# A change to a kernel

A Trainium2 kernel in Tile for eight cores. Each change is traced through the code before it is run; then its result is given, and at the end why.

## The reference

~~~python
import numpy as np
import jax
import jax.numpy as jnp
def _softmax(x, axis=-1):
    return jax.nn.softmax(x, axis=axis)
def _gelu(x):
    return jax.nn.gelu(x, approximate=True)
def _silu(x):
    return jax.nn.silu(x)
def _sigmoid(x):
    return jax.nn.sigmoid(x)
def _layernorm(x, axis=-1, eps=1e-05):
    m = jnp.mean(x, axis=axis, keepdims=True)
    v = jnp.var(x, axis=axis, keepdims=True)
    return (x - m) / jnp.sqrt(v + eps)
def _scatter_add(tgt, idx, src, axis=0):
    return tgt.at[idx].add(src)
def _segment_sum(src, seg, n):
    return jax.ops.segment_sum(src, seg, n)
kernel_name = 'mk_seq_preln_d1_jaxref_r8_2a67a3'
def setup_float32(seed: int=0):
    np.random.seed(seed)
    _w = jnp.asarray
    def _L0_attn_setup():
        import jax, jax.numpy as jnp
        import numpy as np
        EMBED_DIM = 128
        NUM_HEADS = 16
        HEAD_DIM = EMBED_DIM // NUM_HEADS
        NUM_DECAYS = 2
        BATCH = 2
        SEQ = 256
        W_SCALE = 0.02
        key = jax.random.key(0)
        ks = jax.random.split(key, 12)
        d = EMBED_DIM
        inp = {'x': jax.random.normal(ks[0], (BATCH, SEQ, d), dtype=jnp.float32), 'Wq': jax.random.normal(ks[1], (d, d), dtype=jnp.float32) * W_SCALE, 'bq': jnp.zeros((d,), dtype=jnp.float32), 'Wk': jax.random.normal(ks[2], (d, d), dtype=jnp.float32) * W_SCALE, 'bk': jnp.zeros((d,), dtype=jnp.float32), 'Wv': jax.random.normal(ks[3], (d, d), dtype=jnp.float32) * W_SCALE, 'bv': jnp.zeros((d,), dtype=jnp.float32), 'Wo': jax.random.normal(ks[4], (d, d), dtype=jnp.float32) * W_SCALE, 'bo': jnp.zeros((d,), dtype=jnp.float32), 'decay_params': jax.random.uniform(ks[5], (NUM_HEADS, NUM_DECAYS), dtype=jnp.float32), 'mix_weights': jax.random.normal(ks[6], (NUM_HEADS, NUM_DECAYS), dtype=jnp.float32)}
        return inp
    _L0_attn_in = _L0_attn_setup()
    def _L0_ffn_setup():
        import jax, jax.numpy as jnp
        import numpy as np
        TOP_P = 0.8
        B, T, H, F, E = (2, 256, 128, 512, 8)
        key = jax.random.key(0)
        k0, k1, k2, k3 = jax.random.split(key, 4)
        x = jax.random.normal(k0, (B, T, H), jnp.float32)
        Wr = jax.random.normal(k1, (H, E), jnp.float32) * 0.02
        br = jnp.zeros((E,), jnp.float32)
        W1 = jax.random.normal(k2, (E, H, F), jnp.float32) * 0.02
        b1 = jnp.zeros((E, F), jnp.float32)
        W2 = jax.random.normal(k3, (E, F, H), jnp.float32) * 0.02
        b2 = jnp.zeros((E, H), jnp.float32)
        return {'x': x, 'Wr': Wr, 'br': br, 'W1': W1, 'b1': b1, 'W2': W2, 'b2': b2}
    _L0_ffn_in = _L0_ffn_setup()
    _d = {'L0_attn_x': _L0_attn_in['x'], 'L0_attn_Wq': _L0_attn_in['Wq'], 'L0_attn_bq': _L0_attn_in['bq'], 'L0_attn_Wk': _L0_attn_in['Wk'], 'L0_attn_bk': _L0_attn_in['bk'], 'L0_attn_Wv': _L0_attn_in['Wv'], 'L0_attn_bv': _L0_attn_in['bv'], 'L0_attn_Wo': _L0_attn_in['Wo'], 'L0_attn_bo': _L0_attn_in['bo'], 'L0_attn_decay_params': _L0_attn_in['decay_params'], 'L0_attn_mix_weights': _L0_attn_in['mix_weights'], 'L0_ffn_Wr': _L0_ffn_in['Wr'], 'L0_ffn_br': _L0_ffn_in['br'], 'L0_ffn_W1': _L0_ffn_in['W1'], 'L0_ffn_b1': _L0_ffn_in['b1'], 'L0_ffn_W2': _L0_ffn_in['W2'], 'L0_ffn_b2': _L0_ffn_in['b2']}
    _x0 = _d['L0_attn_x']
    _d['L0_attn_x'] = jax.random.normal(jax.random.fold_in(jax.random.key(0), 1), (1, 2048, 128), dtype=_x0.dtype)
    del _x0
    return _d
def reference_float32(L0_attn_x, L0_attn_Wq, L0_attn_bq, L0_attn_Wk, L0_attn_bk, L0_attn_Wv, L0_attn_bv, L0_attn_Wo, L0_attn_bo, L0_attn_decay_params, L0_attn_mix_weights, L0_ffn_Wr, L0_ffn_br, L0_ffn_W1, L0_ffn_b1, L0_ffn_W2, L0_ffn_b2):
    def _L0_attn_ref(x, Wq, bq, Wk, bk, Wv, bv, Wo, bo, decay_params, mix_weights):
        import jax, jax.numpy as jnp
        import numpy as np
        EMBED_DIM = 128
        NUM_HEADS = 16
        HEAD_DIM = EMBED_DIM // NUM_HEADS
        NUM_DECAYS = 2
        BATCH = 2
        SEQ = 256
        W_SCALE = 0.02
        B, S, _ = x.shape
        H, D = (NUM_HEADS, HEAD_DIM)
        def proj(W, b):
            return (jnp.einsum('bse,fe->bsf', x, W) + b).reshape(B, S, H, D).transpose(0, 2, 1, 3)
        q = proj(Wq, bq)
        k = proj(Wk, bk)
        v = proj(Wv, bv)
        attn_scores = jnp.einsum('bhqd,bhkd->bhqk', q, k) / jnp.sqrt(jnp.float32(D))
        t = jnp.arange(S, dtype=jnp.float32)
        time_diffs = jnp.abs(t[:, None] - t[None, :])
        dp = jnp.clip(decay_params, 0.01, 0.9999)
        decay_masks = dp[:, :, None, None] ** time_diffs[None, None, :, :]
        mix = jax.nn.softmax(mix_weights, axis=-1)
        decay_mask = jnp.einsum('hnqk,hn->hqk', decay_masks, mix)
        attn_scores = attn_scores * decay_mask[None]
        attn_probs = jax.nn.softmax(attn_scores, axis=-1)
        out = jnp.einsum('bhqk,bhkd->bhqd', attn_probs, v)
        out = out.transpose(0, 2, 1, 3).reshape(B, S, H * D)
        return jnp.einsum('bse,fe->bsf', out, Wo) + bo
    def _L0_ffn_ref(x, Wr, br, W1, b1, W2, b2):
        import jax, jax.numpy as jnp
        import numpy as np
        TOP_P = 0.8
        B, T, H, F, E = (2, 256, 128, 512, 8)
        probs = jax.nn.softmax(x @ Wr + br, axis=-1)
        sorted_idx = jnp.argsort(-probs, axis=-1)
        sorted_probs = jnp.take_along_axis(probs, sorted_idx, axis=-1)
        cum = jnp.cumsum(sorted_probs, axis=-1)
        mask = cum < TOP_P
        mask = mask.at[..., 0].set(True)
        inv = jnp.argsort(sorted_idx, axis=-1)
        keep = jnp.take_along_axis(mask, inv, axis=-1)
        gate = probs * keep
        h = jax.nn.relu(jnp.einsum('bth,ehf->betf', x, W1) + b1[None, :, None, :])
        y = jnp.einsum('betf,efh->beth', h, W2) + b2[None, :, None, :]
        return jnp.einsum('bte,beth->bth', gate, y)
    x = L0_attn_x
    x = x + _L0_attn_ref(_layernorm(x, axis=-1), L0_attn_Wq, L0_attn_bq, L0_attn_Wk, L0_attn_bk, L0_attn_Wv, L0_attn_bv, L0_attn_Wo, L0_attn_bo, L0_attn_decay_params, L0_attn_mix_weights)
    x = x + _L0_ffn_ref(_layernorm(x, axis=-1), L0_ffn_Wr, L0_ffn_br, L0_ffn_W1, L0_ffn_b1, L0_ffn_W2, L0_ffn_b2)
    return x
_drawn_inputs = setup_float32
def setup_float32(seed=0):
    import zlib
    import numpy as np
    out = dict(_drawn_inputs(seed))
    spreads = {'L0_attn_bq': (0.0, 0.8),
     'L0_attn_bk': (0.0, 0.8),
     'L0_attn_bv': (0.0, 0.378),
     'L0_attn_bo': (0.0, 0.1),
     'L0_ffn_br': (0.0, 0.389),
     'L0_ffn_b1': (0.0, 0.8),
     'L0_ffn_b2': (0.0, 0.268)}
    factors = {'L0_attn_Wq': 8.0,
     'L0_attn_Wk': 8.0,
     'L0_attn_Wv': 8.0,
     'L0_attn_decay_params': 8.0,
     'L0_attn_mix_weights': 8.0,
     'L0_ffn_W1': 2.807}
    for name, (base, spread) in spreads.items():
        noise = np.random.default_rng([zlib.crc32(name.encode()), seed]).standard_normal(out[name].shape)
        drawn = base * np.exp(spread * noise) if base else spread * noise
        out[name] = jnp.asarray(drawn.astype(out[name].dtype))
    for name, factor in factors.items():
        out[name] = (out[name] * factor).astype(out[name].dtype)
    return out
def setup_inputs():
    return {k: jnp.asarray(v).astype(jnp.bfloat16) for k, v in setup_float32(0).items()}
def reference(**inputs):
    out = reference_float32(**{k: v.astype(jnp.float32) for k, v in inputs.items()})
    return jax.tree.map(lambda v: v.astype(jnp.bfloat16), out)
~~~

## The kernel

This version passes the check below. Parts that the changes do not touch are left out, as marked.

~~~python
import numpy as np
import ml_dtypes
import concourse.bass as bass
from concourse import mybir
from concourse.bass_isa import ReduceOp
DT = mybir.dt
BF = DT.bfloat16
F32 = DT.float32
ALU = mybir.AluOpType
AF = mybir.ActivationFunctionType
AX = mybir.AxisListType
ET = mybir.EngineType
PSUM = bass.MemoryType.PSUM
S, E, H, D, NX, FF = 2048, 128, 16, 8, 8, 512
P = 128
RS8 = float(1.0 / np.sqrt(8.0))
JUNK = 0
LO, HI = 1e-27, 1e36
SHIFT = -40.0
def input_shard_spec():
    return {}
def _head(T, g, hh):
    return 2 * (4 * T + g) + hh
def _constants():
    perm = np.zeros((P, 2, P), np.float32)
    hs = np.zeros((32, 2, 2, P), np.float32)
    hmask = np.zeros((P, 2), np.float32)
    hd0 = np.zeros((P, 2, H), np.float32)
    for row in range(P):
        g, hh, n, d = row // 32, (row // 16) % 2, (row // 8) % 2, row % 8
        hmask[row, hh] = 1
        for T in range(2):
            h = _head(T, g, hh)
            perm[h * D + d, T, row] = 1
            hs[h * 2 + n, T, 0, row] = 1
            hs[h * 2 + 1 - n, T, 1, row] = 1
            if d == 0:
                hd0[row, T, h] = 1
    ident = np.eye(P, dtype=np.float32)
    le = np.zeros((P, NX, NX), np.float32)
    for e in range(NX):
        le[:, e, e + 1 :] = 1e-37
    odd = (np.arange(P) % 2).astype(np.float32)[:, None]
    id8 = np.broadcast_to(np.eye(NX, dtype=np.float32), (P, NX, NX))
    c1 = np.concatenate(
        [ident, perm.reshape(P, -1), hmask, hd0.reshape(P, -1), le.reshape(P, -1), id8.reshape(P, -1), odd], axis=1
    )
    sel = np.zeros((P, 2, 2, P), np.float32)
    for T in range(2):
        for hh in range(2):
            for g in range(4):
                for d in range(D):
                    sel[_head(T, g, hh) * D + d, T, hh, 32 * g + 8 * hh + d] = 1
    sel = np.concatenate([sel.reshape(P, -1), ident - 1.0 / P], axis=1)
    et = np.zeros((8, 8), np.float32)
    for pid in range(8):
        for r in range(1, 8):
            et[pid, r] = 256 * (7 - r) if pid + r >= 8 else 256 * (r - 1)
    return hs.reshape(32, -1).astype(ml_dtypes.bfloat16), c1.astype(ml_dtypes.bfloat16), sel.astype(ml_dtypes.bfloat16), et
def kernel(tc, ins, outs):
    nc = tc.nc
    x = ins["L0_attn_x"][0]
    out = outs[0][0]
    hsnp, c1np, selnp, etnp = _constants()
    hsd = nc.inline_tensor(hsnp, name="hsd")
    c1d = nc.inline_tensor(c1np, name="c1d")
    seld = nc.inline_tensor(selnp, name="seld")
    etd = nc.inline_tensor(etnp, name="etd")
    mscr = nc.dram_tensor("mscr", [H, 256], BF, kind="Internal")
    with (
        tc.sbuf_pool(name="c", bufs=1) as cp,
        tc.sbuf_pool(name="w", bufs=2) as wp,
        tc.sbuf_pool(name="pp", bufs=10) as pp,
        tc.tile_pool(name="ps_s", bufs=3, space=PSUM) as pss,
        tc.tile_pool(name="ps_a", bufs=1, space=PSUM) as psa,
        tc.tile_pool(name="ps_m", bufs=1, space=PSUM) as psm,
    ):
        _body(tc, nc, ins, x, out, hsd, c1d, seld, etd, mscr, cp, wp, pp, pss, psa, psm)
def _body(tc, nc, ins, x, out, hsd, c1d, seld, etd, mscr, cp, wp, pp, pss, psa, psm):
    nvec, nact, npe, npool, nsp = nc.vector, nc.scalar, nc.tensor, nc.gpsimd, nc.sync
    WARM = 0
    def ps_tile(shape, dt=F32, name="pm", warm=0):
        warm = warm and WARM
        if not warm:
            return psm.tile(shape, dt, name=name, tag="pm")
        t = psm.tile([P, 512], F32, name=name, tag="pm")
        keep_warm(t, warm)
        n = int(np.prod(shape[1:]))
        v = t[: shape[0], 0:n]
        if len(shape) == 3:
            v = v.rearrange("p (a b) -> p a b", a=shape[1])
        return v
    def keep_warm(t, k, n=512):
        for _ in range(k):
            npe.matmul(t[:, 0:n], junk[:, 0:P], junk[:, 0:n], start=True, stop=True)
    def add_zeros(t, k):
        for _ in range(k):
            npe.matmul(t, junk[:, 0:P], junk[:], start=False, stop=False, skip_group_check=True)
    def sp_tile(name="sp"):
        return pss.tile([P, 2, 512], F32, name=name, tag="sp")
    pro = tc.manual_schedule(engines={ET.PE, ET.Activation, ET.DVE})
    pro.__enter__()
    junk = cp.tile([P, 512], BF, name="junk")
    nvec.memset(junk[:], 0.0)
    spid = nsp.partition_id()
    vpid = nvec.partition_id()
    side = [nvec.snap(((vpid + r) & 8) >> 3) for r in range(8)]
    xr = [cp.tile([P, 2, E], BF, name=f"x{r}") for r in range(8)]
    def load_x(r):
        b = nsp.snap(((spid + r) & 7) * 256) if r else nsp.snap(spid * 256)
        nsp.dma_start(out=xr[r][:], in_=x[bass.ds(b, 256), :].rearrange("(t p) e -> p t e", p=P))
    NC1 = c1d.shape[1]
    c1 = cp.tile([P, NC1], BF, name="c1")
    dpm = cp.tile([32, 2], BF, name="dpm")
    hs = cp.tile([32, 4, P], BF, name="hs_sel")
    brb = cp.tile([P, 2], BF, name="brb")
    et = cp.tile([P, 8], F32, name="et")
    wnat = cp.tile([P, 4, E], BF, name="wnat")
    bcol = cp.tile([P, 1], BF, name="bcol")
    nact.dma_start(out=c1[:], in_=c1d[:, :])
    nact.dma_start(out=hs[:], in_=hsd[:, :].rearrange("p (a b) -> p a b", a=4))
    nact.dma_start(out=dpm[:, 0:1], in_=ins["L0_attn_decay_params"].rearrange("h n -> (h n)").unsqueeze(1))
    nact.dma_start(out=dpm[:, 1:2], in_=ins["L0_attn_mix_weights"].rearrange("h n -> (h n)").unsqueeze(1))
    nact.preload_act_table_set("natural_log_exp_and_others")
    load_x(0)
    npool.dma_start(out=wnat[:, 1, :], in_=ins["L0_attn_Wq"][:, :])
    npool.dma_start(out=wnat[:, 0, :], in_=ins["L0_attn_Wk"][:, :])
    load_x(1)
    npool.dma_start(out=brb[:, 1:2], in_=ins["L0_attn_bk"][:].unsqueeze(1))
    npool.dma_start(out=brb[:, 0:1], in_=ins["L0_attn_bq"][:].unsqueeze(1))
    load_x(2)
    nsp.dma_start(out=wnat[:, 2, :], in_=ins["L0_attn_Wv"][:, :])
    nsp.dma_start(out=et[:], in_=etd[bass.ds(spid, 1), :].to_broadcast([P, 8]))
    for r in range(3, 8):
        load_x(r)
    nsp.dma_start(out=wnat[:, 3, :], in_=ins["L0_attn_Wo"][:, :])
    nsp.dma_start(out=bcol[:, 0:1], in_=ins["L0_attn_bv"][:].unsqueeze(1))
    selc = cp.tile([P, 5 * P], BF, name="sel")
    sel = selc[:, 0 : 4 * P].rearrange("p (a b c) -> p a b c", a=2, b=2)
    center = selc[:, 4 * P : 5 * P]
    w1 = cp.tile([P, NX, FF], BF, name="w1")
    w2 = cp.tile([P, NX, 4, E], BF, name="w2")
    wr = cp.tile([P, NX], BF, name="wr")
    brow = cp.tile([1, E + NX], BF, name="brow")
    b1n = cp.tile([32, P], BF, name="b1n")
    b2n = cp.tile([NX, E], BF, name="b2n")
    b1bc = cp.tile([P, NX * FF], BF, name="b1bc")
    nsp.dma_start(out=selc[:], in_=seld[:, :])
    nsp.dma_start(out=brow[:, 0:E], in_=ins["L0_attn_bo"][:].unsqueeze(0))
    nsp.dma_start(out=brow[:, E : E + NX], in_=ins["L0_ffn_br"][:].unsqueeze(0))
    nsp.dma_start(out=b1n[:], in_=ins["L0_ffn_b1"].rearrange("e (c p) -> (e c) p", p=P))
    nsp.dma_start(out=b2n[:], in_=ins["L0_ffn_b2"][:, :])
    nsp.dma_start(out=wr[:], in_=ins["L0_ffn_Wr"][:, :])
    nsp.dma_start(out=w1[:], in_=ins["L0_ffn_W1"].rearrange("e h f -> h e f"))
    nsp.dma_start(out=b1bc[:], in_=ins["L0_ffn_b1"].rearrange("e f -> (e f)").unsqueeze(0).to_broadcast([P, NX * FF]))
    nsp.dma_start(out=w2[:], in_=ins["L0_ffn_W2"].rearrange("e (c p) h -> p e c h", p=P))
    o = 0
    def cslice(n):
        nonlocal o
        r = c1[:, o : o + n]
        o += n
        return r
    ident = cslice(P)
    c_perm = cslice(2 * P)
    c_hmask = cslice(2)
    c_hd0, c_le, c_id8 = cslice(2 * H), cslice(64), cslice(64)
    c_oddb = cslice(1)
    eps = cp.tile([P, 1], F32, name="eps")
    nvec.memset(eps[:], 1e-5)
    mhalf = cp.tile([P, 2], F32, name="mhalf")
    nvec.memset(mhalf[:], -0.5)
    onesc = cp.tile([P, 1], BF, name="onesc")
    nvec.memset(onesc[:], 1.0)
    mean = cp.tile([P, P], BF, name="mean")
    npool.memset(mean[:], 1.0 / P)
    ones1 = cp.tile([1, P], BF, name="ones1")
    nvec.memset(ones1[:], 1.0)
    it = cp.tile([P, 2, 258], F32, name="it")
    npool.iota(it[:, 0, :], pattern=[[1, 258]], base=0, channel_multiplier=0, allow_small_or_imprecise_dtypes=True)
    npool.iota(it[:, 1, :], pattern=[[-1, 258]], base=257, channel_multiplier=0, allow_small_or_imprecise_dtypes=True)
    def ln_stats(nt, tiles, tag, act=False):
        st = wp.tile([P, nt, 6], F32, name="bst", tag="bst" + tag, bufs=4)
        mv = wp.tile([P, nt, 2], F32, name="bmv", tag="bmv" + tag, bufs=4)
        rs = wp.tile([P, nt], F32, name="rs", tag="rs" + tag, bufs=4)
        for i, t in enumerate(tiles):
            nvec.bn_stats(out=st[:, i, :], in_=t)
        for i in range(nt):
            nvec.bn_aggr(out=mv[:, i, :], in_=st[:, i, :])
        if act:
            nact.activation(rs[:], mv[:, :, 1], AF.Ln, bias=eps[:])
            nact.activation(rs[:], rs[:], AF.Exp, scale=-0.5)
        else:
            npool.tensor_scalar(out=rs[:], in0=mv[:, :, 1], scalar1=1e-5, scalar2=None, op0=ALU.add)
            npool.tensor_tensor(out=rs[:], in0=rs[:], in1=mhalf[:, 0:nt], op=ALU.pow)
        return mv, rs
    XN, XT, KT, VT = {}, {}, {}, {}
    pos1, pos2 = {}, {}
    def at(d, n, f):
        d.setdefault(n, []).append(f)
    HALF = {3: 1, 4: 3, 5: 4}
    def prep_ln(r, fast):
        MV[r] = ln_stats(2, [xr[r][:, i, :] for i in range(2)], "1", act=fast)
        prep_norm(r, npool, (0,) if r in HALF else (0, 1))
        if r in HALF:
            at(pos2, HALF[r], lambda: prep_norm(r, nvec, (1,)))
    MV = {}
    def prep_norm(r, eng, part=(0, 1)):
        mv, rs = MV[r]
        xn = XN[r] if r in XN else wp.tile([P, 2, E], BF, name="xn", bufs=4)
        for i in part:
            eng.tensor_scalar(
                out=xn[:, i, :], in0=xr[r][:, i, :], scalar1=mv[:, i, 0:1], scalar2=rs[:, i : i + 1],
                op0=ALU.subtract, op1=ALU.mult,
            )
        XN[r] = xn
    def prep_xt(*rs, act=False):
        xT = cp.tile([P, 256 * len(rs)], BF, name=f"xT{rs[0]}")
        pt = ps_tile([P, 2 * len(rs), P], BF)
        for j, r in enumerate(rs):
            for i in range(2):
                npe.transpose(pt[:, 2 * j + i, :], XN[r][:, i, :], ident)
            XT[r] = xT[:, 256 * j : 256 * j + 256]
        if act:
            nact.activation(xT[:], pt[:], AF.Copy)
        else:
            nvec.tensor_copy(xT[:], pt[:])
    def prep_k(r, between=None):
        kt = cp.tile([P, 2, 256], BF, name=f"kt{r}")
        ps = ps_tile([P, 2, 256], warm=1)
        for T in range(2):
            npe.matmul(ps[:, T, :], wkT[:, T, :], XT[r], start=True, stop=True)
        if between:
            between()
        for T in range(2):
            nvec.scalar_tensor_tensor(
                out=kt[:, T, :], in0=ps[:, T, :], scalar=brw[:, 1, T : T + 1],
                in1=tab[:, T, bass.ds(side[r], 1), 1:257].rearrange("p o f -> p (o f)"), op0=ALU.add, op1=ALU.mult,
            )
        KT[r] = kt
    def prep_v(r, pool=None):
        vt = cp.tile([P, 4, NX, 32], BF, name=f"vt{r}")
        npool.memset(vt[:, :, :, 16:32], 1.0)
        ps = psa.tile([P, 4, P], F32, name="v0", tag="acc") if pool else ps_tile([P, 4, P])
        for i in range(4):
            npe.matmul(ps[:, i, :], XT[r + i // 2][:, i % 2 * P : i % 2 * P + P], wvT[:], start=True, stop=True)
        nvec.tensor_copy(vt[:, :, :, 0:16], ps[:, :, :].rearrange("p t (a b) -> p t a b", a=8))
        VT[r], VT[r + 1] = vt[:, 0:2], vt[:, 2:4]
    wkT = cp.tile([P, 2, P], BF, name="wkT")
    wqT = cp.tile([P, 2, P], BF, name="wqT")
    wvT = cp.tile([P, P], BF, name="wvT")
    dpc = cp.tile([P, 2], F32, name="dpc")
    lnp = cp.tile([P, 2], F32, name="lnp")
    tab = cp.tile([P, 2, 2, 258], BF, name="tab")
    mx = cp.tile([P, 2], F32, name="mx")
    md = cp.tile([P, 2, 2], F32, name="md")
    me = cp.tile([P, 2, 2], F32, name="me")
    msum = cp.tile([P, 2], F32, name="msum")
    mix = cp.tile([P, 2], F32, name="mix")
    mixs = cp.tile([P, 2], F32, name="mixs")
    brw = cp.tile([P, 2, 2], F32, name="brw")
    hm = cp.tile([P, 2], F32, name="hm")
    sc = cp.tile([P, 2, 8], F32, name="sc")
    ksp = cp.tile([P, 2, 2, P], BF, name="ksp")
    q0m = cp.tile([P, 2, 256], BF, name="q0m")
    qsp = cp.tile([P, 2, 2, 2, P], BF, name="qsp")
    def special_k(ch):
        ko = P if ch == 0 else 0
        tb = tab[:, :, 0, 1:129] if ch == 0 else tab[:, :, 1, 129:257]
        nvec.tensor_tensor(out=ksp[:, ch, :, :], in0=kown[:, :, ko : ko + P], in1=tb, op=ALU.mult)
    def special_q(ch):
        t = wp.tile([P, 2, P], BF, name="qst")
        tb = tab[:, :, 1, 130:258] if ch == 0 else tab[:, :, 0, 0:128]
        nvec.tensor_tensor(out=t[:], in0=q0m[:, :, ch * P : ch * P + P], in1=tb, op=ALU.mult)
        for hh in range(2):
            nvec.tensor_scalar(
                out=qsp[:, ch, :, hh, :], in0=t[:], scalar1=hm[:, hh : hh + 1], scalar2=None, op0=ALU.mult
            )
    wt = psa.tile([P, 512], F32, name="wt", tag="acc")
    keep_warm(wt, 7)
    MV[0] = ln_stats(2, [xr[0][:, i, :] for i in range(2)], "0", act=True)
    dvp = ps_tile([P, 2, 2, 2])
    for T in range(2):
        for w in range(2):
            npe.matmul(dvp[:, T, w, :], hs[:, 2 * T + w, :], dpm[:], start=True, stop=True)
    keep_warm(wt, 1)
    wqp, wkp = sp_tile("wqp"), sp_tile("wkp")
    npe.matmul(wqp[:, 0, 0:256], wnat[:, 1, :], c_perm[:], start=True, stop=True)
    npe.matmul(wkp[:, 0, 0:256], wnat[:, 0, :], c_perm[:], start=True, stop=True)
    dv = cp.tile([P, 2, 2, 2], F32, name="dv")
    nvec.tensor_copy(dv[:], dvp[:])
    nvec.tensor_scalar(out=dpc[:], in0=dv[:, :, 0, 0], scalar1=0.01, scalar2=0.9999, op0=ALU.max, op1=ALU.min)
    nvec.tensor_tensor(out=mx[:], in0=dv[:, :, 0, 1], in1=dv[:, :, 1, 1], op=ALU.max)
    nvec.tensor_tensor(out=md[:], in0=dv[:, :, :, 1], in1=mx[:].unsqueeze(2).to_broadcast([P, 2, 2]), op=ALU.subtract)
    prep_norm(0, nvec)
    nact.activation(lnp[:], dpc[:], AF.Ln)
    nact.activation(me[:], md[:], AF.Exp)
    nact.activation(wqT[:], wqp[:, 0, 0:256].rearrange("p (a b) -> p a b", a=2), AF.Copy)
    nact.activation(wkT[:], wkp[:, 0, 0:256].rearrange("p (a b) -> p a b", a=2), AF.Copy)
    prep_xt(0, act=True)
    nact.activation(tab[:, 0, :, :], it[:], AF.Exp, scale=lnp[:, 0:1])
    MV[1] = ln_stats(2, [xr[1][:, i, :] for i in range(2)], "1")
    nvec.tensor_tensor(out=msum[:], in0=me[:, :, 0], in1=me[:, :, 1], op=ALU.add)
    nvec.reciprocal(msum[:], msum[:])
    keep_warm(wt, 2)
    bps = ps_tile([P, 2, 2])
    for T in range(2):
        npe.matmul(bps[:, T, :], c_perm[:, T * P : T * P + P], brb[:], start=True, stop=True)
    nvec.tensor_tensor(out=mix[:], in0=me[:, :, 0], in1=msum[:], op=ALU.mult)
    nvec.tensor_scalar(out=mixs[:], in0=mix[:], scalar1=RS8, scalar2=None, op0=ALU.mult)
    nvec.tensor_copy(brw[:].rearrange("p a t -> p t a"), bps[:])
    npool.tensor_copy(hm[:], c_hmask)
    nact.activation(tab[:, 1, :, :], it[:], AF.Exp, scale=lnp[:, 1:2])
    prep_norm(1, npool)
    qk, k0p, q1p = sp_tile("qk"), sp_tile("k0p"), psa.tile([P, 512], F32, name="q1p", tag="acc")
    kown = cp.tile([P, 2, 256], BF, name="kown")
    npe.matmul(qk[:, 0, 0:256], wqT[:, 0, :], XT[0], start=True, stop=True)
    npe.matmul(q1p[:, 0:256], wqT[:, 1, :], XT[0], start=True, stop=True)
    npe.matmul(k0p[:, 0, 0:256], wkT[:, 0, :], XT[0], start=True, stop=True)
    npe.matmul(qk[:, 1, 0:256], wkT[:, 1, :], XT[0], start=True, stop=True)
    jw = ps_tile([P, 512])
    npe.matmul(jw[:, 0:P], wnat[:, 2, :], ident[:], start=True, stop=True)
    nact.activation(wvT[:], jw[:, 0:P], AF.Copy)
    nvec.tensor_scalar(
        out=q0m[:, 0, :], in0=qk[:, 0, 0:256], scalar1=brw[:, 0, 0:1], scalar2=mixs[:, 0:1], op0=ALU.add, op1=ALU.mult
    )
    nvec.tensor_scalar(
        out=q0m[:, 1, :], in0=q1p[:, 0:256], scalar1=brw[:, 0, 1:2], scalar2=mixs[:, 1:2], op0=ALU.add, op1=ALU.mult
    )
    nvec.tensor_scalar(out=kown[:, 0, :], in0=k0p[:, 0, 0:256], scalar1=brw[:, 1, 0:1], scalar2=None, op0=ALU.add)
    nact.activation(kown[:, 1, :], qk[:, 1, 0:256], AF.Identity, bias=brw[:, 1, 1:2])
    for T in range(2):
        nact.activation(sc[:, T, :], et[:], AF.Exp, scale=lnp[:, T : T + 1])
    keep_warm(jw, 8)
    special_q(0)
    special_k(0)
    qT = cp.tile([P, 2, 2, 2, 2, P], BF, name="qT")
    qd = cp.tile([P, 2, 2, 2, P], BF, name="qd")
    def q_sides(ch, bb=None):
        qs = wp.tile([P, 2, 2, P], BF, name="qs")
        for sd in range(2):
            o2 = ch * P + (2 if sd == 0 else 0)
            nvec.tensor_tensor(
                out=qs[:, sd, :, :], in0=q0m[:, :, ch * P : ch * P + P], in1=tab[:, :, 1 - sd, o2 : o2 + P], op=ALU.mult
            )
        for hh in range(2):
            nvec.tensor_scalar(
                out=qT[:, ch, :, :, hh, :], in0=qs[:], scalar1=hm[:, hh : hh + 1], scalar2=None, op0=ALU.mult
            )
    def q_diag(ch):
        for hh in range(2):
            nvec.tensor_scalar(
                out=qd[:, ch, :, hh, :], in0=q0m[:, :, ch * P : ch * P + P], scalar1=hm[:, hh : hh + 1],
                scalar2=None, op0=ALU.mult,
            )
    QS = {}
    def make_q(ch, r):
        t = wp.tile([P, 2, 2, P], BF, name="qsel", tag="qsel", bufs=5)
        for T in range(2):
            nvec.tensor_scalar(
                out=t[:, T, :, :], in0=qT[:, ch, bass.ds(side[r], 1), T, :, :].rearrange("p o b c -> p (o b) c"),
                scalar1=sc[:, T, r : r + 1], scalar2=None, op0=ALU.mult,
            )
        QS[ch, r] = t
    dmsk = cp.tile([P, H, P], BF, name="dmsk")
    hd = cp.tile([P, 2, H], BF, name="hd")
    def diag_mask0():
        for T in range(2):
            nvec.tensor_scalar(
                out=hd[:, T, :], in0=c_hd0[:, T * H : T * H + H], scalar1=mix[:, T : T + 1], scalar2=None, op0=ALU.mult
            )
    def diag_mask1():
        ps = ps_tile([H, P])
        for T in range(2):
            npe.matmul(ps[:], hd[:, T, :], tab[:, T, 0, 0:P], start=(T == 0), stop=(T == 1))
        mext = cp.tile([H, 256], BF, name="mext")
        nvec.tensor_copy(mext[:, 127:255], ps[:])
        nvec.tensor_copy(mext[:, 0:127], ps[:, 127:0:-1])
        nvec.memset(mext[:, 255:256], 0.0)
        nsp.dma_start(out=mscr[:, :], in_=mext[:])
        nsp.dma_start(out=dmsk[:], in_=bass.AP(mscr, 0, [[1, P], [256, H], [1, P]]))
    woT = cp.tile([P, 2, P], BF, name="woT")
    woP = cp.tile([P, 2, 2, 2, E], BF, name="woP")
    bvb = cp.tile([P, P], BF, name="bvb")
    b1T = cp.tile([P, 32], F32, name="b1T")
    boc = cp.tile([1, 2, E], BF, name="boc")
    xcen = cp.tile([P, E], F32, name="xcen")
    def x_cen():
        npool.tensor_scalar(
            out=xcen[:], in0=xr[0][:, 1, :], scalar1=MV[0][0][:, 1, 0:1], scalar2=None, op0=ALU.subtract
        )
    def wo_a():
        ps = ps_tile([P, 2, P])
        npe.matmul(ps[:, 0, :], wnat[:, 3, :], ident[:], start=True, stop=True)
        npe.matmul(ps[:, 1, :], wnat[:, 3, :], center, start=True, stop=True)
        nvec.tensor_copy(woT[:], ps[:])
        npool.tensor_copy(bvb[:], bcol[:, 0:1].to_broadcast([P, P]))
    def wo_b(v):
        ps = ps_tile([P, 2, 2, E])
        for T in range(2):
            for hh in range(2):
                npe.matmul(ps[:, T, hh, :], sel[:, T, hh, :], woT[:, v, :], start=True, stop=True)
        nvec.tensor_copy(woP[:, v], ps[:])
    def bo_c():
        sm = cp.tile([1, 2], F32, name="bosum")
        nvec.tensor_reduce(out=sm[:, 0:1], in_=brow[:, 0:E], axis=AX.X, op=ALU.add)
        nvec.tensor_scalar(out=sm[:, 1:2], in0=sm[:, 0:1], scalar1=1.0 / E, scalar2=None, op0=ALU.mult)
        nvec.tensor_copy(boc[:, 0, :], brow[:, 0:E])
        nvec.tensor_scalar(out=boc[:, 1, :], in0=brow[:, 0:E], scalar1=sm[:, 1:2], scalar2=None, op0=ALU.subtract)
    nb1 = cp.tile([P, 32], F32, name="nb1")
    b1m = cp.tile([P, NX, 4, NX], BF, name="b1m")
    b2h = cp.tile([NX, E], F32, name="b2h")
    b2hb = cp.tile([NX, E], BF, name="b2hb")
    def b1_t():
        ps = ps_tile([P, 32], BF)
        npe.transpose(ps[:], b1n[:], ident[0:32, 0:32])
        nvec.tensor_copy(b1T[:], ps[:])
        nvec.tensor_scalar(out=nb1[:], in0=b1T[:], scalar1=-1.0, scalar2=None, op0=ALU.mult)
        nvec.tensor_tensor(
            out=b1m[:], in0=b1T[:].rearrange("p (e c) -> p e c", e=NX).unsqueeze(3).to_broadcast([P, NX, 4, NX]),
            in1=c_id8.rearrange("p (e k) -> p e k", e=NX).unsqueeze(2).to_broadcast([P, NX, 4, NX]), op=ALU.mult,
        )
    def b2_a(part):
        ps = ps_tile([NX, E])
        for e in (4 * part + 1, 4 * part + 3):
            for c in range(4):
                npe.matmul(
                    ps[:], b1m[:, e, c, :], w2[:, e, c, :], start=(e % 4 == 1 and c == 0), stop=(e % 4 == 3 and c == 3)
                )
        nvec.tensor_tensor(out=(b2hb if part else b2h)[:], in0=ps[:], in1=(b2h if part else b2n)[:], op=ALU.add)
    SP, PT = {}, {}
    accs = {}
    def operands(ch, kb):
        r, kk = kb // 2, kb % 2
        if r:
            return KT[r][:, :, kk * P : kk * P + P], QS[ch, r]
        if kb == ch:
            return kown[:, :, kk * P : kk * P + P], qd[:, ch, :, :, :]
        return ksp[:, ch, :, :], qsp[:, ch, :, :, :]
    def emit_s(ch, kb, halves=(0, 1), warm=0):
        kt, qv = operands(ch, kb)
        for half in halves:
            sp = SP[ch, kb, half] = sp_tile()
            if warm and half == halves[0]:
                keep_warm(sp[:, 0, :], 1, warm)
        for T in range(2):
            for half in halves:
                for g in (2 * half, 2 * half + 1):
                    sl = slice(32 * g, 32 * g + 32)
                    npe.matmul(
                        SP[ch, kb, half][:, g % 2, T * 256 : T * 256 + 256], kt[sl, T, :], qv[sl, T, :, :],
                        start=True, stop=True,
                    )
        if kb == ch:
            for half in halves:
                emit_mask(ch, kb, half)
    SM = {}
    def emit_mask(ch, kb, half):
        sp = SP[ch, kb, half]
        sm = wp.tile([P, 2, 2, 2, P], F32, name="sm")
        for gg in range(2):
            g = 2 * half + gg
            mk = dmsk[:].rearrange("p (t g h) i -> p t g h i", t=2, g=4)[:, :, g, :, ::-1]
            nvec.tensor_tensor(
                out=sm[:, gg, :, :, :], in0=sp[:, gg, :].rearrange("p (t h q) -> p t h q", t=2, h=2), in1=mk, op=ALU.mult
            )
        SM[ch, half] = sm
    def diag_piece(ch, g):
        kt, qv = operands(ch, ch)
        half = g // 2
        if g % 2 == 0:
            SM[ch, half] = wp.tile([P, 2, 2, 2, P], F32, name="sm", tag=f"smp{half}")
        ps = ps_tile([P, 512])
        sl = slice(32 * g, 32 * g + 32)
# ... lines 474 to 476 left out
        nvec.tensor_tensor(
            out=SM[ch, half][:, g % 2], in0=ps[:].rearrange("p (t h q) -> p t h q", t=2, h=2), in1=mk, op=ALU.mult
        )
    def emit_e(ch, kb, held=None):
        res = []
        for half in range(2):
            sp = SP.get((ch, kb, half))
            pt = (cp if held else pp).tile([P, 2, 2, 2, P], BF, name=f"pth{half}{held}" if held else "pt")
            if kb == ch:
                nact.activation(pt[:], SM[ch, half][:], AF.Exp, bias=SHIFT)
            else:
                nact.activation(pt[:].rearrange("p a b c d -> p a (b c d)"), sp[:], AF.Exp, bias=SHIFT)
            res.append(pt)
        PT[ch, kb] = res
    def emit_pv(ch, kb, first, last):
        r, kk = kb // 2, kb % 2
        if first:
            acc_t = psa.tile([P, 512], F32, name="acc")
# ... lines 495 to 503 left out
    pay = cp.tile([P, E + 2], BF, name="pay")
    npool.memset(pay[:, E:], 0.0)
    resa = cp.tile([P, E], BF, name="resa")
    again = cp.tile([P, E], BF, name="again")
    res = [resa[:], pay[:, 0:E]]
    dsts = list(res)
    tsn = cp.tile([P, 16, 32], BF, name="tsn")
    npool.memset(tsn[:], 0.0)
    st8 = {}
    def mid_a(ch):
        acc = accs[ch]
        tsp = wp.tile([P, 16, 32], F32, name="tsp")
        rc = wp.tile([P, 16], F32, name="rc")
        osb = wp.tile([P, 512], BF, name="osb")
# ... lines 518 to 520 left out
        nvec.tensor_tensor(
            out=tsn[:, :, 0:16], in0=tsp[:, :, 0:16], in1=rc[:].unsqueeze(2).to_broadcast([P, 16, 16]), op=ALU.mult
        )
        nvec.transpose(osb[:], tsn[:].rearrange("p a b -> p (a b)"))
        st8["osb", ch] = osb
    okc = cp.tile([P, 2, 2, 16], BF, name="okc")
    flag = cp.tile([1, 2], DT.int32, name="flag")
    def guard_a(ch):
        t = st8["tsp", ch]
        npool.tensor_scalar(out=okc[:, ch, 0, :], in0=t[:, :, 16], scalar1=LO, scalar2=None, op0=ALU.is_gt)
        npool.tensor_scalar(out=okc[:, ch, 1, :], in0=t[:, :, 16], scalar1=HI, scalar2=None, op0=ALU.is_lt)
    def guard_b(ps):
        st8["cntp"] = ps
        npe.matmul(ps, onesc[:], okc[:].rearrange("p a b c -> p (a b c)"), start=True, stop=True)
    cnt = cp.tile([1, 1], F32, name="cnt")
    def guard_c():
        nvec.tensor_reduce(out=cnt[:], in_=st8["cntp"], axis=AX.X, op=ALU.add)
    def guard_d():
        nvec.tensor_copy(flag[:, 0:1], cnt[:])
    def guard_e():
        nvec.tensor_scalar(out=pay[0:1, E : E + 1], in0=cnt[:], scalar1=64.0 * P, scalar2=None, op0=ALU.is_equal)
    def out_pre(v, ps):
        npe.matmul(ps, ones1[:], boc[:, v, :], start=True, stop=False)
        npe.matmul(ps, bvb[:], woT[:, v, :], start=False, stop=False)
    def out_main(ch, v, ps):
        osb = st8["osb", ch]
        for i in range(4):
            npe.matmul(ps, osb[:, i * P : i * P + P], woP[:, v, i // 2, i % 2, :], start=False, stop=(i == 3))
    def mid_b(ch):
        ps = ps_tile([P, E])
        out_pre(0, ps[:])
        out_main(ch, 0, ps[:])
        add_x(ch, ps[:])
    def add_x(ch, ps):
        x1 = st8["x1", ch] = wp.tile([P, E], F32, name="x1")
        nvec.tensor_tensor(out=x1[:], in0=ps, in1=xr[0][:, ch, :], op=ALU.add)
    def mid_b2(ch):
        st8["ln", ch] = ln_stats(1, [st8["x1", ch][:]], "2")
    def mid_b3(ch):
        mv, rs = st8["ln", ch]
        xn2 = wp.tile([P, E], BF, name="xn2")
        nvec.tensor_scalar(
            out=xn2[:], in0=st8["x1", ch][:], scalar1=mv[:, 0, 0:1], scalar2=rs[:, 0:1], op0=ALU.subtract, op1=ALU.mult
        )
        st8["xn2", ch] = xn2
    def cen_x(ps):
        xc = st8["xc"] = wp.tile([P, E], BF, name="xc")
        nvec.tensor_tensor(out=xc[:], in0=ps, in1=xcen[:], op=ALU.add)
    def cen_stats():
        st = wp.tile([P, 6], F32, name="cst")
        mv = wp.tile([P, 2], F32, name="cmv")
        rs = st8["rs"] = wp.tile([P, 2], F32, name="crs")
        nvec.bn_stats(out=st[:], in_=st8["xc"][:])
        nvec.bn_aggr(out=mv[:], in_=st[:])
        nact.activation(rs[:, 0:1], mv[:, 1:2], AF.Ln, bias=eps[:])
        nact.activation(rs[:, 1:2], rs[:, 0:1], AF.Exp, scale=-0.5)
    def cen_norm():
        xn2 = st8["xn2", 1] = wp.tile([P, E], BF, name="xn2")
        nvec.tensor_scalar(out=xn2[:], in0=st8["xc"][:], scalar1=st8["rs"][:, 1:2], scalar2=None, op0=ALU.mult)
    def mid_c(ch, pt=None, between=None):
        pt = ps_tile([P, P], BF)[:] if pt is None else pt
        npe.transpose(pt, st8["xn2", ch][:], ident)
        if between:
            between()
        xT = wp.tile([P, P], BF, name="xT2")
        nvec.tensor_copy(xT[:], pt)
        st8["xT", ch] = xT
    def router_a(ch, ps=None):
        xT = st8["xT", ch]
        ps = ps_tile([P, NX]) if ps is None else ps
        sc4 = wp.tile([P, 4], F32, name="rsc")
        pr = wp.tile([P, NX], F32, name="pr")
        npe.matmul(ps[:, 0:NX], ones1[:], brow[:, E : E + NX], start=True, stop=False)
        npe.matmul(ps[:, 0:NX], xT[:], wr[:], start=False, stop=True)
        st8["rt", ch] = (ps[:, 0:NX], sc4, pr)
    def router_m(ch):
        lg, sc4, pr = st8["rt", ch]
        nvec.tensor_reduce(out=sc4[:, 0:1], in_=lg, axis=AX.X, op=ALU.max)
        if ch == 0:
            t = wp.tile([P, NX], F32, name="lg")
            nvec.tensor_copy(t[:], lg)
            st8["rt", ch] = (t[:], sc4, pr)
        nvec.tensor_scalar(out=sc4[:, 1:2], in0=sc4[:, 0:1], scalar1=-1.0, scalar2=None, op0=ALU.mult)
    def router_a2(ch):
        lg, sc4, pr = st8["rt", ch]
        nact.activation(pr[:], lg, AF.Exp, bias=sc4[:, 1:2], accum_out=sc4[:, 2:3])
    def router_steps(ch):
        ps, sc4, pr = st8["rt", ch]
        pj = pr[:].unsqueeze(1).to_broadcast([P, NX, NX])
        pe = pr[:].unsqueeze(2).to_broadcast([P, NX, NX])
        ge = wp.tile([P, NX, NX], F32, name="ge")
        cr = wp.tile([P, 2, NX], F32, name="cr")
        gate = wp.tile([P, NX], F32, name="gate")
        gb = wp.tile([P, NX], BF, name="gateb")
        st8["gate", ch], st8["gb", ch] = gate, gb
        yield nvec.tensor_tensor(out=ge[:], in0=pj, in1=pe, op=ALU.subtract)
        yield nvec.reciprocal(sc4[:, 3:4], sc4[:, 2:3])
        yield nvec.tensor_tensor(out=ge[:], in0=ge[:], in1=c_le.rearrange("p (a b) -> p a b", a=NX), op=ALU.is_ge)
        yield nvec.tensor_scalar(out=sc4[:, 2:3], in0=sc4[:, 2:3], scalar1=0.8, scalar2=None, op0=ALU.mult)
        yield nvec.tensor_tensor(out=ge[:], in0=ge[:], in1=pj, op=ALU.mult)
        yield nvec.tensor_reduce(out=cr[:, 0, :], in_=ge[:], axis=AX.X, op=ALU.add)
        yield nvec.tensor_tensor(out=cr[:, 1, :], in0=cr[:, 0, :], in1=pr[:], op=ALU.is_le)
        yield nvec.scalar_tensor_tensor(
            out=cr[:, 0, :], in0=cr[:, 0, :], scalar=sc4[:, 2:3], in1=cr[:, 1, :], op0=ALU.is_lt, op1=ALU.max
        )
        yield nvec.scalar_tensor_tensor(
            out=gate[:], in0=pr[:], scalar=sc4[:, 3:4], in1=cr[:, 0, :], op0=ALU.mult, op1=ALU.mult
        )
        yield nvec.tensor_copy(gb[:], gate[:])
    def router_b(ch):
        pt = ps_tile([NX, P], BF)
        npe.transpose(pt[:], st8["gb", ch][:], ident)
        gT = wp.tile([NX, P], BF, name="gT")
        nvec.tensor_copy(gT[:], pt[:])
        st8["gT", ch] = gT
    def router_c(ch):
        x1 = st8["x1", ch]
        ps = ps_tile([P, E])
        npe.matmul(ps[:], st8["gT", ch][:], (b2n if ch else b2hb)[:], start=True, stop=True)
        nvec.tensor_tensor(out=x1[:], in0=ps[:], in1=x1[:], op=ALU.add)
    def ffn_bias(e, ps):
        for c in range(4):
            i = e * FF + c * P
            npe.matmul(
                ps[:, c * P : c * P + P], b1bc[:, i : i + P], mean[:], start=(c == 0), stop=False, skip_group_check=True
            )
    def ffn_h(ch, e, ps):
        xT = st8["xT", ch]
        for c in range(4):
            npe.matmul(
                ps[:, c * P : c * P + P], w1[:, e, c * P : c * P + P], xT[:], start=(ch == 0), stop=True,
                skip_group_check=(ch == 1),
            )
        st8["hp", ch, e] = ps
    def ffn_r(ch, e, eng):
        ps = st8["hp", ch, e]
        hs = wp.tile([P, 4, P], BF, name="hs", tag="hs", bufs=8)
        pv = ps[:, 0:512].rearrange("p (c t) -> p c t", c=4)
        if eng == "act":
            nact.activation(hs[:], pv, AF.Relu)
        elif eng == "bias":
            for c in range(4):
                nact.activation(hs[:, c, :], pv[:, c, :], AF.Relu, bias=b1T[:, 4 * e + c : 4 * e + c + 1])
        elif eng == "dve":
            nvec.tensor_scalar(out=hs[:], in0=pv, scalar1=0.0, scalar2=None, op0=ALU.max)
# ... lines 666 to 670 left out
    def ffn_y(ch, e, ps):
        hs = st8["hs", ch, e]
        for c in range(4):
            npe.matmul(ps[:], hs[:, c, :], w2[:, e, c, :], start=(c == 0), stop=(c == 3))
        st8["yp", ch, e] = ps
    def ffn_acc(ch, e, last):
        x1, gate = st8["x1", ch], st8["gate", ch]
        dst = dsts[ch] if last else x1[:]
        nvec.scalar_tensor_tensor(
            out=dst, in0=st8["yp", ch, e][:], scalar=gate[:, e : e + 1], in1=x1[:], op0=ALU.mult, op1=ALU.add
        )
    slots = [(0, 1), (1, 0)] + [(0, kb) for kb in range(2, 16)] + [(0, 0)]
    slots += [(1, kb) for kb in (2, 3, 4, 5, 6, 7, 8, 1, 9, 10, 11, 12, 13, 14, 15)]
    N = len(slots)
# ... lines 685 to 712 left out
    for ch, ns in enumerate((((pos1, 13), (pos2, 13), (pos1, 14), (pos1, 15)), ((pos1, 20), (pos2, 20), (pos1, 21), (pos2, 22)))):
# ... lines 714 to 754 left out
    ZN, FEW = 2, {7: 1, 22: 1, 23: 0, 24: 1, 25: 0, 26: 1, 27: 1, 28: 1, 29: 1}
    for n in range(N + 1):
# ... lines 757 to 770 left out
        if n < 2:
            keep_warm(q1p, 3)
        elif n == 18:
            keep_warm(ps_tile([P, 512]), ZN)
        elif accs and n != 17 and n < 30:
            add_zeros(accs[max(accs)][:], FEW.get(n, ZN))
        for f in pos2.get(n, ()):
            f()
    def yacc():
        return psa.tile([P, 512], F32, name="yacc", tag="acc")
# ... lines 781 to 783 left out
    for e in (0, 2, 4, 6):
        ffn_r(0, e, "bias")
    def bias(*es, warm=0):
        t = sp_tile("hB")
        if warm:
            keep_warm(t[:, 0, :], warm)
        for i, e in enumerate(es):
            ffn_bias(e, t[:, i, :])
            hB[e] = t[:, i, :]
    def h(*es):
        for e in es:
            ffn_h(1, e, hB[e])
    def relu(*es):
        for e in es:
            ffn_r(1, e, "act")
    def acc(e, i):
        gate, x1 = st8["gate", 1], st8["x1", 1]
        a = x1b if i % 2 else x1
        if i == 1:
            nvec.tensor_scalar(
                out=a[:], in0=st8["yp", 1, e][:], scalar1=gate[:, e : e + 1], scalar2=None, op0=ALU.mult
            )
        else:
            nvec.scalar_tensor_tensor(
                out=a[:], in0=st8["yp", 1, e][:], scalar=gate[:, e : e + 1], in1=a[:], op0=ALU.mult, op1=ALU.add
            )
    x1b = wp.tile([P, E], F32, name="x1b")
# ... lines 811 to 813 left out
    out_pre(1, pc[:])
    bias(0, 1, warm=1)
    ffn_y(0, 0, yacc()[:, 0:E])
    bias(2, 3)
    ffn_acc(0, 0, False)
    out_main(1, 1, pc[:])
# ... lines 820 to 826 left out
    ffn_acc(0, 2, False)
    bias(4, 6)
    ffn_y(0, 4, yacc()[:, 0:E])
    late = ps_tile([P, 512])
# ... lines 831 to 839 left out
    every0 = cp.tile([P, 8, E], BF, name="every0")
# ... lines 841 to 851 left out
    for i, _ in enumerate(router_steps(1)):
# ... lines 853 to 856 left out
        elif i == 8:
            guard_e()
    bias(5, 7)
    ffn_y(1, 0, yacc()[:, 0:E])
    ffn_y(1, 1, ps_tile([P, E])[:])
# ... lines 862 to 881 left out
    acc(7, 6)
    nvec.tensor_tensor(out=res[1], in0=st8["x1", 1][:], in1=x1b[:], op=ALU.add)
    npool.tensor_copy(again[:], resa[:])
    dsts[0] = again[:]
    pro.__exit__(None, None, None)
    def shifted():
        for ch in range(2):
            top = [wp.tile([P, 2, 512], F32, name=f"top{half}", tag=f"top{half}", bufs=1) for half in range(2)]
# ... lines 890 to 903 left out
            for kb in range(16):
# ... lines 905 to 908 left out
                for half in range(2):
                    new = SM[ch, half][:].rearrange("p g t h q -> p g (t h q)") if kb == ch else SP[ch, kb, half][:]
                    d = wp.tile([P, 2, 512], F32, name="shf", tag="shf")
                    nvec.tensor_tensor(out=d[:], in0=new, in1=top[half][:], op=ALU.subtract)
                    pt = pp.tile([P, 2, 2, 2, P], BF, name="pt")
                    nact.activation(pt[:].rearrange("p a b c d -> p a (b c d)"), d[:], AF.Exp)
                    pts.append(pt)
                PT[ch, kb] = pts
# ... lines 917 to 937 left out
            for e in range(NX):
# ... lines 939 to 941 left out
                ffn_h(ch, e, hp[:, 0, :])
                ffn_r(ch, e, "act" if ch else "max" if e % 2 else "bias")
                ffn_y(ch, e, ps_tile([P, E]))
                ffn_acc(ch, e, e == NX - 1)
# ... lines 946 to 948 left out
    every = cp.tile([P, 8, E + 2], BF, name="every")
    every_again = cp.tile([P, 8, E], BF, name="every_again")
# ... lines 951 to 958 left out
    good = cp.tile([1, 2], F32, name="good")
    goodi = cp.tile([1, 2], DT.int32, name="goodi")
    flags = cp.tile([1, 8], F32, name="flags")
    nact.activation(flags[:], every[0:1, :, E], AF.Copy, accum_out=good[:, 0:1])
    nact.activation(goodi[:, 0:1], good[:, 0:1], AF.Copy)
    all_ok = nc.values_load(goodi[0:1, 0:1], engines=[ET.SP], min_val=0, max_val=8)
    with tc.If(all_ok < 8, preferred_fallthrough_block=False):
        nsp.dma_start(out=ov[:, :, 0, :], in_=every_again[:])
~~~

## The check

Each version is built for the chip and then run in the instruction-level simulator with its race detector on. The run must end, and the outputs must be finite and agree with the reference within bounds. A version can fail by a data race, a semaphore race, a deadlock, NaN or inf, wrong values, a read of memory that it has not written, or a refusal by the build. The simulator fills memory that was never written with NaN and refuses most reads of bytes that still belong to an earlier tile. Tile gives a tile its slot at its first write; tiles of one tag take their slots in the order in which the code first writes them, while other ready work may be reordered; a deadlock over slots is found when the kernel is built. The race detector takes semaphore waits and drains, with what follows from them, as order. Queue order serves between TensorE's matmuls and transposes, except in the row-tile case below; on another engine it does not order a compute instruction's write after an earlier compute instruction's read, whatever the distance. It also counts as data races, when nothing orders them, two engines on one PSUM bank and 32-partition quadrant, reads included; two matmuls from different row tiles of one tiling mode into one bank and quadrant; and two Pool instructions in which different Q7 cores both read or both write the same 16 partitions, the cores being counted from each operand's start partition. A wait on an engine's compute instruction covers its earlier compute instructions. Most reads of SBUF or PSUM bytes last written under another tensor's name are refused, padding included.

## Change 1, to the kernel above

~~~diff
--- before.py
+++ after.py
@@ -16,7 +16,7 @@
 RS8 = float(1.0 / np.sqrt(8.0))
 JUNK = 0
 LO, HI = 1e-27, 1e36
-SHIFT = -40.0
+SHIFT = -60.0
 def input_shard_spec():
     return {}
 def _head(T, g, hh):
@@ -268,12 +268,11 @@
         tb = tab[:, :, 0, 1:129] if ch == 0 else tab[:, :, 1, 129:257]
         nvec.tensor_tensor(out=ksp[:, ch, :, :], in0=kown[:, :, ko : ko + P], in1=tb, op=ALU.mult)
     def special_q(ch):
-        t = wp.tile([P, 2, P], BF, name="qst")
         tb = tab[:, :, 1, 130:258] if ch == 0 else tab[:, :, 0, 0:128]
-        nvec.tensor_tensor(out=t[:], in0=q0m[:, :, ch * P : ch * P + P], in1=tb, op=ALU.mult)
         for hh in range(2):
-            nvec.tensor_scalar(
-                out=qsp[:, ch, :, hh, :], in0=t[:], scalar1=hm[:, hh : hh + 1], scalar2=None, op0=ALU.mult
+            nvec.scalar_tensor_tensor(
+                out=qsp[:, ch, :, hh, :], in0=q0m[:, :, ch * P : ch * P + P], scalar=hm[:, hh : hh + 1], in1=tb,
+                op0=ALU.mult, op1=ALU.mult,
             )
     wt = psa.tile([P, 512], F32, name="wt", tag="acc")
     keep_warm(wt, 7)
@@ -326,11 +325,11 @@
     nvec.tensor_scalar(
         out=q0m[:, 1, :], in0=q1p[:, 0:256], scalar1=brw[:, 0, 1:2], scalar2=mixs[:, 1:2], op0=ALU.add, op1=ALU.mult
     )
-    nvec.tensor_scalar(out=kown[:, 0, :], in0=k0p[:, 0, 0:256], scalar1=brw[:, 1, 0:1], scalar2=None, op0=ALU.add)
+    nact.activation(kown[:, 0, :], k0p[:, 0, 0:256], AF.Identity, bias=brw[:, 1, 0:1])
     nact.activation(kown[:, 1, :], qk[:, 1, 0:256], AF.Identity, bias=brw[:, 1, 1:2])
     for T in range(2):
         nact.activation(sc[:, T, :], et[:], AF.Exp, scale=lnp[:, T : T + 1])
-    keep_warm(jw, 8)
+    keep_warm(jw, 5)
     special_q(0)
     special_k(0)
     qT = cp.tile([P, 2, 2, 2, 2, P], BF, name="qT")
~~~

### Trace

1. The diff, hunk by hunk.
 - `SHIFT` goes from -40.0 to -60.0. It is the bias of both `AF.Exp` calls in `emit_e`, so it scales every `pt`, the accumulators `acc`, and the denominators tested in `guard_a` against `LO, HI = 1e-27, 1e36`.
 - `special_q` drops the tile `t` (tag `qst`, pool `wp`). Two `scalar_tensor_tensor` calls now write `qsp[:, ch, :, hh, :]` directly from `q0m`, `hm` and `tb`.
 - `kown[:, 0, :]` moves from VectorE to ScalarE. It reads PSUM tile `k0p` with bias `brw[:, 1, 0:1]`.
 - `keep_warm(jw, 8)` becomes `keep_warm(jw, 5)`: three fewer matmuls into the `pm` bank.

2. `SHIFT`, lower end. Can a denominator fall under `LO`? exp(-60) is about 8.76e-27, so the test asks for a sum of exp(score) above 1e-27 / 8.76e-27 = 0.114. A head with fast decay has nearly all 2048 scores near 0, giving about 2040 × 8.76e-27 = 1.8e-23, four orders above `LO`.

 For slow-decay heads, q and k elements have spread about sqrt(128 × 0.16² + 0.64) ≈ 2, so scores have spread about 4. For one query the scores vary over 2048 keys on both sides of a mean, and that mean comes from q·bk / sqrt(8). With |q| ≈ 10 and |bk| ≈ 2.3, the worst mean is about -8. The key spread for such a q is about 10 × 1.8 / 2.83 ≈ 6.4, so hundreds of keys still lie above 0. The sum is far over 0.114, and `is_gt LO` holds.

3. `SHIFT`, upper end. A score would need to exceed 60 + ln(1e36 / 2048) ≈ 135 to trip `HI`. The shift widened that margin by 20, and scores of a few tens do not approach it.

4. Do small terms underflow harmfully? exp(s - 60) reaches the smallest normal number, about 1.2e-38, at s ≈ -27.3. `pt` is bf16, which has fp32's exponent range. A lost term has weight under exp(-27) against a sum of at least order 1, which is invisible in a bf16 output.

 `acc` and `tsp` are fp32. A reciprocal of 1.8e-23 is about 5.5e22, which is finite. The product `tsp * rc` is a normalised average of order 1 before it is written to bf16 `tsn`. The softmax ratio does not depend on the shift. The lines of `mid_a` that form `rc` are left out, as is most of `emit_pv`; nothing printed there names another constant tied to -40. `shifted` subtracts `top` instead of using `SHIFT` in its printed exponentials, so the fallback stays independent.

5. Is the new immediate legal? `bias=SHIFT` was already a Python float passed the same way, and only its value changes. The Trainium skill's ScalarE page says scale and bias may be immediates; -60.0 is an exact fp32 value.

6. `special_q`, shapes. For `ch` = 0, `q0m[:, :, 0:128]` is [128, 2, 128], `tb = tab[:, :, 1, 130:258]` is [128, 2, 128], and `qsp[:, 0, :, hh, :]` is [128, 2, 128]. For `ch` = 1, `tb = tab[:, :, 0, 0:128]` has the same shape, with `q0m[:, :, 128:256]`. The scalar `hm[:, hh : hh + 1]` is fp32 [128, 1]. The operator computes (q0m × hm) × tb, which equals the old (q0m × tb) × hm because `hm` holds 0 or 1. One bf16 rounding remains, where the old form rounded into `t` and then multiplied by 0 or 1. The values agree.

7. Is the operand set legal on VectorE? Both tensor inputs are in SBUF and start at partition 0, as does the scalar. The hang the Trainium skill describes for two SBUF inputs in different quadrants needs different start quadrants, and here all match. `prep_k` uses the same instruction with a PSUM `in0`; this one has no PSUM input, so the limit of one PSUM input is not touched.

8. Who writes those bytes before the first read? `hm` is written by `npool.tensor_copy(hm[:], c_hmask)`, earlier in the code. Both halves of `q0m` are written by the two `tensor_scalar` calls just above. `tab[:, 0]` and `tab[:, 1]` come from two ScalarE Exp calls over all 258 columns. All are Tile tiles, so each dependency, including VectorE after VectorE on `q0m`, gets a wait from access tracking unless an earlier wait already covers it. The removed `t` carried only its own write-read pair and the slot waits of tag `qst`, and nobody else reads it. Dropping the tag frees space.

9. `kown` on ScalarE. `k0p[:, 0, 0:256]` is fp32 PSUM, written by one matmul with `start=True, stop=True`; the 256 columns read are the 256 written. `brw[:, 1, 0:1]` is fp32 [128, 1], written by `nvec.tensor_copy(brw...)` from `bps` before this point. `AF.Identity` with an AP bias already follows on the next line in the same fp32-PSUM to bf16-SBUF form. in + bias equals the old add. The function needs a table entry: the Trainium skill says a load is placed for any activation that lacks one, and the adjacent Identity call has the same need.

10. Bank conflicts. `sp_tile` is [128, 2, 512] fp32: two banks of 2 KiB. `k0p` is used only in its first bank, by TensorE and then ScalarE. `qk[:, 0]` is read by VectorE and `qk[:, 1]` by ScalarE, in separate banks. So could ScalarE on `k0p` meet VectorE in the same bank? VectorE no longer touches `k0p`, so no two readers share it.

11. Slots of tag `sp`: three slots, with tiles `wqp`, `wkp`, `qk`, `k0p` in that order. `k0p` takes the slot of `wqp`, released by the ScalarE copy into `wqT`. That copy is earlier on ScalarE and is also needed by the `qk` matmul. Later score tiles reusing the `k0p` slot now wait on ScalarE's Identity instead of VectorE's add; Tile's release depends on all accessors.

12. Does the manual order on ScalarE make a cycle? In sequence it has `tab[:, 1]`, `wvT`, `kown[:, 0]`, `kown[:, 1]`, then `sc`. `wvT` needs `jw`, which needs the `pm` slot from `bps`, freed by VectorE's `brw` copy. That copy precedes both `q0m` writes. `kown[:, 0]` needs the `k0p` matmul, issued before `jw`'s. VectorE then waits in `special_k` for `kown`; ScalarE's path to `kown` needs nothing from VectorE past `brw`. No loop exists.

13. `keep_warm(jw, 5)`: trips 0, 2 and 4 each write 512 columns with `start=True` from zeroed `junk`. The `wvT` read of `jw[:, 0:P]` precedes them and the tile dependency orders it. No later printed line reads `jw`, so the count affects timing only.

14. Weighing. No step produced a fault. The riskiest new access is ScalarE's read of `k0p`, closed by the single TensorE writer and sole reader of that bank and by `brw` being written earlier. The riskiest number is `LO` under the new shift, closed by 1.8e-23 against 1e-27. What remains is the left-out lines. The forecast is that the version passes.

Verdict before the run: it passes the check (chance of passing: 93 in 100).

### Result

The version passed the check.

## Why change 1 passed

A near version produced NaN or inf:

~~~text
concourse.bass_interp.WorkerFailure: Worker process crashed during simulation: 1 (exit code 1), 6 (exit code 1), 7 (exit code 1)
Worker 1 raised bass_rust.NonfiniteError: dt.float32@sp_326_set:[[1024, 128], [1, 1024]]_acted has 232 nonfinite elements, 0.177001953125%
(The other workers' errors are in this exception's `raised`, and on stderr.)
~~~

From that version to this one:

~~~diff
--- before.py
+++ after.py
@@ -17,5 +17,5 @@
 JUNK = 0
 LO, HI = 1e-27, 1e36
-SHIFT = 60.0
+SHIFT = -60.0
 def input_shard_spec():
     return {}
@@ -269,10 +269,9 @@
         nvec.tensor_tensor(out=ksp[:, ch, :, :], in0=kown[:, :, ko : ko + P], in1=tb, op=ALU.mult)
     def special_q(ch):
-        t = wp.tile([P, 2, P], BF, name="qst")
         tb = tab[:, :, 1, 130:258] if ch == 0 else tab[:, :, 0, 0:128]
-        nvec.tensor_tensor(out=t[:], in0=q0m[:, :, ch * P : ch * P + P], in1=tb, op=ALU.mult)
         for hh in range(2):
-            nvec.tensor_scalar(
-                out=qsp[:, ch, :, hh, :], in0=t[:], scalar1=hm[:, hh : hh + 1], scalar2=None, op0=ALU.mult
+            nvec.scalar_tensor_tensor(
+                out=qsp[:, ch, :, hh, :], in0=q0m[:, :, ch * P : ch * P + P], scalar=hm[:, hh : hh + 1], in1=tb,
+                op0=ALU.mult, op1=ALU.mult,
             )
     wt = psa.tile([P, 512], F32, name="wt", tag="acc")
@@ -327,9 +326,9 @@
         out=q0m[:, 1, :], in0=q1p[:, 0:256], scalar1=brw[:, 0, 1:2], scalar2=mixs[:, 1:2], op0=ALU.add, op1=ALU.mult
     )
-    nvec.tensor_scalar(out=kown[:, 0, :], in0=k0p[:, 0, 0:256], scalar1=brw[:, 1, 0:1], scalar2=None, op0=ALU.add)
+    nact.activation(kown[:, 0, :], k0p[:, 0, 0:256], AF.Identity, bias=brw[:, 1, 0:1])
     nact.activation(kown[:, 1, :], qk[:, 1, 0:256], AF.Identity, bias=brw[:, 1, 1:2])
     for T in range(2):
         nact.activation(sc[:, T, :], et[:], AF.Exp, scale=lnp[:, T : T + 1])
-    keep_warm(jw, 8)
+    keep_warm(jw, 5)
     special_q(0)
     special_k(0)
~~~

The place where this could most easily have broken is the sign and size of `SHIFT`, the bias of both `AF.Exp` calls in `emit_e`. In the near version the line reads `SHIFT = 60.0`, so each `pt` holds exp(score + 60). Fp32 and bf16 end near 3.4e38, whose logarithm is about 88.7, so any score above about 28.7 becomes inf. The message fits: 232 nonfinite elements in an activation result of shape [128, 1024], the size of one `sp` tile, and 232 / 131072 = 0.177 %. Its name, `sp_326_set` ending in `_acted`, points to the second call, `AF.Exp, bias=SHIFT` on `sp[:]`; that mapping is likely, since the message does not quote the line.

With `SHIFT = -60.0` overflow needs a score above about 148.7. At the lower end, a row's sum of exp(score) must exceed 1e-27 / 8.76e-27 = 0.114 to clear `LO`, and 2040 scores near 0 give 1.8e-23. The softmax ratio does not depend on the shift.

The other edits hold from the code: `hm` is 0 or 1, so the fused product in `special_q` equals the old one, and `kown[:, 0, :]` takes the same Identity-with-bias form as its neighbour.

On a chip. No chip run of this version is shown, and a pass in the simulator leaves that open.

The trace in hindsight. Steps 2 to 4 decided it: they bound the shift on both sides, and step 3's threshold, 60 + ln(1e36 / 2048) = 60 + 75.3 ≈ 135, recounts. Step 13 is false: "trips 0, 2 and 4 each write 512 columns with `start=True` from zeroed `junk`"; `range(5)` runs five trips, 0 to 4, and all five write. Step 2's key spread and its claim of "hundreds of keys" above 0 are estimates, resting on a guessed |q|; the pass shows only that the outputs stayed right, not that `LO` was never tripped, since `shifted` can supply the result. Step 4 rested partly on left-out lines of `mid_a` and `emit_pv`.

To carry over. When a constant softmax shift changes, check its sign and bound exp(score + shift) at both ends: against the fp32 and bf16 maximum for the largest score, and against the kernel's own denominator guard for the smallest row sum.
